# A change to a kernel

A Trainium2 kernel in raw Bass. Each change is traced through the code before it is run; then its result is given, and at the end why.

## The inputs

From the reference program:

~~~python
kernel_name = 'mk_adaln_attn_ffn_d1_seqx_r8_3b5f33'
~~~

The reference program's inputs, by name, type and shape:

~~~text
x: float32 [32, 128, 128]
cond_512: float32 [32, 64]
L0_cond_weight: float32 [128, 128]
L0_cond_bias: float32 [128]
L0_cond_affine_w: float32 [128, 64]
L0_cond_affine_b: float32 [128]
L0_attn_Wq: float32 [128, 1024]
L0_attn_Wk: float32 [128, 256]
L0_attn_Wv: float32 [128, 256]
L0_attn_Wpost: float32 [1024, 128]
L0_cond2_k_aff_w: float32 [128, 64]
L0_cond2_k_aff_b: float32 [128]
L0_cond2_k_w: float32 [128, 128]
L0_cond2_k_b: float32 [128]
L0_cond2_o_aff_w: float32 [128, 64]
L0_cond2_o_aff_b: float32 [128]
L0_cond2_o_w: float32 [128, 128]
L0_cond2_o_b: float32 [128]
L0_ffn_gate_w: float32 [8, 128]
L0_ffn_W1: float32 [8, 128, 128]
L0_ffn_b1: float32 [8, 128]
L0_ffn_W2: float32 [8, 128, 128]
L0_ffn_b2: float32 [8, 128]
~~~

## The kernel

This version passes the check below. Parts that the changes do not touch are left out, as marked.

~~~python
from contextlib import ExitStack
import numpy as np
import concourse.bass as bass
from concourse import mybir
F32 = mybir.dt.float32
BF16 = mybir.dt.bfloat16
I32 = mybir.dt.int32
ALU = mybir.AluOpType
ACT = mybir.ActivationFunctionType
AX = mybir.AxisListType
P = 128
BATCH = 32
TOKENS = BATCH * P
COND = 64
GROUPS, HPG, KEY = 4, 4, 64
HEADS = GROUPS * HPG
CHUNKS = HEADS * KEY // P
MH, MD = 16, 8
SHIFTS = MH // 2 + 1
EXPERTS = 8
CAP = int(1.25 * TOKENS / EXPERTS)
QUAD = 4
QUADS = BATCH // QUAD
CLAMP = 256.0
EPS = 1e-8
KEY_SCALE = 1.0 / KEY ** 0.5
MIX_SCALE = 1.0 / MD ** 0.5
LOOP_FROM, LOOP_TO = 4, BATCH - 2
def build(nc, xT, condT, aff_wT, aff_b, mod_wT, mod_b, wq, wk, wv, wpost, gate_wT,
          w1, b1T, w2, b2, out):
    ctx = ExitStack()
    with ctx:
        def sb(name, shape, dt=F32):
            return ctx.enter_context(nc.sbuf_tensor(name, shape, dt))
        def pb(name, shape, dt=F32):
            return ctx.enter_context(nc.psum_tensor(name, shape, dt))
        def sem(name):
            return ctx.enter_context(nc.semaphore(name))
        x_all = sb("x_all", [P, TOKENS])
        tok_all = sb("tok_all", [P, TOKENS])
        acc_all = sb("acc_all", [P, BATCH, P])
# ... lines 42 to 58 left out
        b2_rows = sb("b2_rows", [P, P // EXPERTS, P])
# ... lines 60 to 85 left out
        pair = sb("pair", [P, SHIFTS, P])
        score = sb("score", [P, MH, 2 * MH])
        h_max = sb("h_max", [P, MH])
        shifted = sb("shifted", [P, MH, MH])
        weight = sb("weight", [P, 2, MH, MH])
        h_den = sb("h_den", [P, MH])
        h_rden = sb("h_rden", [P, MH])
        mix_lo = sb("mix_lo", [P, MH // 2, P])
        mix_hi = sb("mix_hi", [P, MH // 2, P])
        mix_sum = sb("mix_sum", [P, P])
        mix = sb("mix", [P, P])
# ... lines 97 to 116 left out
        gatesT = sb("gatesT", [P, 2, P])
        w1_now = sb("w1_now", [P, P])
        b1_now = sb("b1_now", [P, 1])
        hT = sb("hT", [P, 2, QUAD * P])
        w2_run = sb("w2_run", [P, EXPERTS, P])
        gate_run = sb("gate_run", [P, EXPERTS, BATCH])
        bank_s = pb("bank_s", [P, HPG, P])
        bank_t = [pb(f"bank_t{i}", [P, HPG, P]) for i in range(2)]
        bank_a = [pb(f"bank_a{i}", [P, 512]) for i in range(2)]
        misc = [pb(f"misc{i}", [P, QUAD, P]) for i in range(3)]
        bank_e = [bank_s, misc[2]]
        bank_b = [bank_a[0], bank_a[1]]
        def att_bank(g):
            return bank_a[g % 2][:, 0:HPG * (KEY + 1)].rearrange("p (w e) -> p w e", e=KEY + 1)
        s_ld_mod, s_ld_modw, s_ld_x0, s_ld_x, s_ld_qkv = (sem("ld_mod"), sem("ld_modw"), sem("ld_x0"),
                                                         sem("ld_x"), sem("ld_qkv"))
        s_ld_post, s_ld_ffn = sem("ld_post"), sem("ld_ffn")
        s_out = sem("out_written")
        s_const, s_blank, s_zero = sem("const"), sem("blank"), sem("zero")
        s_style_mm, s_style, s_sq, s_power_mm = sem("style_mm"), sem("style"), sem("sq"), sem("power_mm")
        s_power, s_root, s_demod = sem("power"), sem("root"), sem("demod")
        s_xs, s_y_mm, s_y_raw, s_yT, s_xy = sem("xs"), sem("y_mm"), sem("y_raw"), sem("yT"), sem("xy")
        s_q_mm, s_q, s_kv_mm, s_k, s_v = sem("q_mm"), sem("q"), sem("kv_mm"), sem("k"), sem("v")
# ... lines 140 to 143 left out
        s_attT_mm, s_attT = sem("attT_mm"), sem("attT")
        s_post_mm, s_x1T, s_x1s, s_kx_mm, s_kxT = sem("post_mm"), sem("x1T"), sem("x1s"), sem("kx_mm"), sem("kxT")
        s_kxn_mm, s_kx2, s_x1n_mm, s_x1n = sem("kxn_mm"), sem("kx2"), sem("x1n_mm"), sem("x1n")
        s_pair, s_score, s_twice, s_mirror = sem("pair"), sem("score"), sem("twice"), sem("mirror")
        s_hmax, s_shifted, s_weight = sem("hmax"), sem("shifted"), sem("weight")
        s_hden, s_hrden, s_lo, s_hi = sem("hden"), sem("hrden"), sem("lo"), sem("hi")
        s_msum, s_mix, s_mixT_mm, s_mixT = sem("msum"), sem("mix"), sem("mixT_mm"), sem("mixT")
        s_o_mm, s_tok, s_tok_kept, s_log_mm, s_log = (sem("o_mm"), sem("tok"), sem("tok_kept"),
                                                      sem("log_mm"), sem("log"))
        s_rt, s_rt_exp, s_cnt_mm, s_gT_mm, s_gT = sem("rt"), sem("rt_exp"), sem("cnt_mm"), sem("gT_mm"), sem("gT")
        s_b2_mm, s_b2_copy, s_b2 = sem("b2_mm"), sem("b2_copy"), sem("b2")
        s_gate_now, s_w2_now, s_b1 = sem("gate_now"), sem("w2_now"), sem("b1")
        s_w1, s_h_mm, s_h, s_e_mm = sem("w1"), sem("h_mm"), sem("h"), sem("e_mm")
        s_e = sem("e")
        ROUTE_STEPS = {}
        def n(b):
            return b + 1
        def need(eng, s, v):
            if not (isinstance(v, int) and v <= 0):
                eng.wait_ge(s, v)
        def has(b):
            return not isinstance(b, int) or 0 <= b < BATCH
        def bank_users(bank, s):
            a, c, h, d = s + 1, s - 1, s - 2, s - 3
            return ((("q0", a, [(s_q, 2 * a + 1)]), ("q1", a, [(s_q, 2 * a + 2)]),
                     ("kv", a, [(s_v, n(a)), (s_k, 4 * n(a))]), ("y", a + 1, [(s_y_raw, n(a + 1))])),
                    (("att0", c, [(s_attT, 2 * c + 1)]), ("neg", s, [(s_neg, n(s))]), ("kx", c, [(s_kxT, n(c))]),
                     ("kxn", c, [(s_kx2, n(c))]), ("o", d, [(s_tok, n(d))])),
                    (("att1", c, [(s_attT, 2 * c + 2)]), ("post", c, [(s_x1T, n(c))]), ("mix", d, [(s_mixT, n(d))]),
                     ("x1n", c, [(s_x1n, n(c))]), ("log", d, [(s_log, n(d))])))[bank]
        def bank_free(eng, bank, s, use):
            now = bank_users(bank, s)
            at = [u[0] for u in now].index(use)
            for _, b, readers in (*reversed(now[:at]), *reversed(bank_users(bank, s - 1))):
                if has(b):
                    for sm, v in readers:
                        eng.wait_ge(sm, v)
                    return
        def slots(eng, slot):
            for s in range(-2, LOOP_FROM):
                slot(s, s % 2)
            with eng.Fori(LOOP_FROM // 2, LOOP_TO // 2) as two:
                slot(two * 2, 0)
                slot(two * 2 + 1, 1)
            for s in range(LOOP_TO, BATCH + 3):
                slot(s, s % 2)
        def col(b):
            return bass.ds(b * P, P)
        block = ctx.enter_context(nc.Block())
        @block.vector
        def _(dve):
            V = nc.vector
            V.memset(ones[:, :], 1.0).then_inc(s_zero, 1)
            V.memset(b2_rows[:, :, :], 0.0).then_inc(s_zero, 1)
            V.memset(k_pad[:, :, :, :, :], 0.0).then_inc(s_zero, 1)
            V.memset(v1[:, :, :, :], 1.0).then_inc(s_zero, 1)
            V.memset(row_max[:, :], 0.0).then_inc(s_zero, 1)
            dve.wait_ge(s_ld_modw, 16)
            V.tensor_tensor(modw_sq[:, :, :], modw_sb[:, :, :], modw_sb[:, :, :], ALU.mult).then_inc(s_sq, 1)
            dve.wait_ge(s_style, 3)
            V.tensor_tensor(style_sq[:, :, :], style[:, :, :], style[:, :, :], ALU.mult).then_inc(s_sq, 1)
            dve.wait_ge(s_power_mm, 1)
            V.tensor_scalar(power[:, :, :], misc[1][:, 0, 0:3 * BATCH].rearrange("p (m b) -> p m b", m=3),
                            EPS, None, ALU.add).then_inc(s_power, 1)
            dve.wait_ge(s_root, 1)
            V.reciprocal(inv_root[:, :, :], root[:, :, :]).then_inc(s_demod, 1)
            dve.wait_ge(s_demod, 1)
            V.tensor_tensor(newton[:, :, :], inv_root[:, :, :], inv_root[:, :, :], ALU.mult).then_inc(s_demod, 1)
            dve.wait_ge(s_demod, 2)
            V.tensor_tensor(newton[:, :, :], newton[:, :, :], power[:, :, :], ALU.mult).then_inc(s_demod, 1)
            dve.wait_ge(s_demod, 3)
            V.tensor_scalar(newton[:, :, :], newton[:, :, :], -0.5, 1.5, ALU.mult, ALU.add).then_inc(s_demod, 1)
            dve.wait_ge(s_demod, 4)
            V.tensor_tensor(demod[:, :, :], newton[:, :, :], inv_root[:, :, :], ALU.mult).then_inc(s_demod, 1)
            dve.wait_ge(s_zero, 5)
            def group_max(s, g):
                dve.wait_ge(s_s_mm, 4 * s + g + 1)
                need(dve, s_neg_mm, n(s - 1))
                V.tensor_reduce(row_max[:, HPG * g:HPG * (g + 1)], bank_s[:, :, :], AX.X,
                                ALU.max).then_inc(s_max, 1)
            def invert(s, g):
                dve.wait_ge(s_av_mm, 4 * s + g + 1)
                need(dve, s_att, 4 * s + g - 1)
                V.reciprocal(recip_den[:, g % 2, :].unsqueeze(2), att_bank(g)[:, :, KEY:KEY + 1]).then_inc(s_rden, 1)
            def normalise(s, g):
                need(dve, s_attT_mm, 2 * n(s - 1))
                dve.wait_ge(s_rden, 4 * s + g + 1)
                V.tensor_tensor(att[:, HPG * g:HPG * (g + 1), :], att_bank(g)[:, :, 0:KEY],
                                recip_den[:, g % 2, :].unsqueeze(2).to_broadcast([P, HPG, KEY]),
                                ALU.mult).then_inc(s_att, 1)
            def slot(s, j):
                a, c, h, d = s + 1, s - 1, s - 2, s - 3
                A, B, C, H, D = has(a), has(s), has(c), has(h), has(d)
# ... lines 237 to 239 left out
                if A:
                    dve.wait_ge(s_yT, n(a))
                    V.tensor_tensor(x_all[:, col(a)], x_all[:, col(a)], yT[:, :], ALU.add).then_inc(s_xy, 1)
                if D:
                    dve.wait_ge(s_weight, n(d))
                    need(dve, s_mix, n(d - 1))
                    V.tensor_tensor(mix_lo[:, :, :].rearrange("p r (h e) -> p r h e", e=MD),
                                    weight[:, jd, 0:MH // 2, :].unsqueeze(3).to_broadcast([P, MH // 2, MH, MD]),
                                    bass.AP(kx2, jd * 2 * P, [[4 * P, P], [MD, MH // 2], [MD, MH], [1, MD]]),
                                    ALU.mult).then_inc(s_lo, 1)
                if D:
                    V.tensor_reduce(h_den[:, :], weight[:, jd, :, :].rearrange("p r h -> p h r"), AX.X,
                                    ALU.add).then_inc(s_hden, 1)
                    dve.wait_ge(s_lo, 4 * d + 1)
                    V.tensor_tensor(mix_lo[:, 0:4, :], mix_lo[:, 0:4, :], mix_lo[:, 4:8, :], ALU.add).then_inc(s_lo, 1)
                if C:
                    dve.wait_ge(s_post_mm, n(c))
                    dve.wait_ge(s_xy, n(c))
                    need(dve, s_x1n_mm, n(c - 1))
                    need(dve, s_x1s, n(c - 1))
                    V.tensor_tensor(x1T[:, :], misc[2][:, 0, :], x_all[:, col(c)], ALU.add).then_inc(s_x1T, 1)
                if D:
                    dve.wait_ge(s_hden, n(d))
                    V.reciprocal(h_rden[:, :], h_den[:, :]).then_inc(s_hrden, 1)
                    dve.wait_ge(s_lo, 4 * d + 2)
                    V.tensor_tensor(mix_lo[:, 0:2, :], mix_lo[:, 0:2, :], mix_lo[:, 2:4, :], ALU.add).then_inc(s_lo, 1)
                    dve.wait_ge(s_lo, 4 * d + 3)
                    V.tensor_tensor(mix_lo[:, 0, :], mix_lo[:, 0, :], mix_lo[:, 1, :], ALU.add).then_inc(s_lo, 1)
                if D:
                    dve.wait_ge(s_lo, 4 * d + 4)
                    dve.wait_ge(s_hi, 4 * d + 4)
                    V.tensor_tensor(mix_sum[:, :], mix_lo[:, 0, :], mix_hi[:, 0, :], ALU.add).then_inc(s_msum, 1)
                    dve.wait_ge(s_hrden, n(d))
                    dve.wait_ge(s_msum, n(d))
                    need(dve, s_mixT_mm, n(d - 1))
                    V.tensor_tensor(mix[:, :].rearrange("p (h e) -> p h e", e=MD),
                                    mix_sum[:, :].rearrange("p (h e) -> p h e", e=MD),
                                    h_rden[:, :].unsqueeze(2).to_broadcast([P, MH, MD]), ALU.mult).then_inc(s_mix, 1)
                if H:
                    dve.wait_ge(s_pair, n(h))
                    need(dve, s_shifted, n(h - 1))
                    V.tensor_reduce(score[:, 0:SHIFTS, 0:MH], pair[:, :, :].rearrange("p r (h e) -> p r h e", e=MD),
                                    AX.X, ALU.add).then_inc(s_score, 1)
                if H:
                    dve.wait_ge(s_score, n(h))
                    V.tensor_copy(score[:, 1:MH // 2, MH:2 * MH], score[:, 1:MH // 2, 0:MH]).then_inc(s_twice, 1)
                if H:
                    dve.wait_ge(s_twice, n(h))
                    top = MH // 2 - 1
                    V.tensor_copy(score[:, SHIFTS:MH, 0:MH],
                                  bass.AP(score, top * (2 * MH - 1) + MH,
                                          [[2 * MH * MH, P], [-(2 * MH - 1), top], [1, MH]])).then_inc(s_mirror, 1)
                if H:
                    dve.wait_ge(s_mirror, n(h))
                    V.tensor_reduce(h_max[:, :], score[:, :, 0:MH].rearrange("p r h -> p h r"), AX.X,
                                    ALU.max).then_inc(s_hmax, 1)
                if H:
                    dve.wait_ge(s_hmax, n(h))
                    need(dve, s_weight, n(h - 1))
                    V.tensor_tensor(shifted[:, :, :], score[:, :, 0:MH],
                                    h_max[:, :].unsqueeze(1).to_broadcast([P, MH, MH]),
                                    ALU.subtract).then_inc(s_shifted, 1)
                if A:
                    dve.wait_ge(s_k, 4 * n(a))
                    need(dve, s_s_mm, 4 * n(a - 2))
                    V.tensor_copy(k16[:, ja, :, :, :], k_pad[:, ja, :, :, :]).then_inc(s_k16, 1)
                if B:
                    invert(s, 0)
                if B:
                    normalise(s, 0)
                if B:
# ... lines 311 to 323 left out
                if has(a + 1):
                    dve.wait_ge(s_y_raw, n(a + 1))
                    need(dve, s_kv_mm, n(a))
                    need(dve, s_xy, n(a))
                    V.tensor_scalar(yT[:, :], y_raw[:, :], CLAMP, -CLAMP, ALU.min, ALU.max).then_inc(s_yT, 1)
                if B:
                    invert(s, 3)
# ... lines 331 to 334 left out
            def step(ins):
                steps[0] += 1
                ins.then_inc(s_rt, 1)
                dve.wait_ge(s_rt, steps[0])
                return steps[0]
            def over_e(t):
                return t[:, :].unsqueeze(2).to_broadcast([P, BATCH, EXPERTS])
            def over_t(t):
                return t[:, :].unsqueeze(1).to_broadcast([P, BATCH, EXPERTS])
            def first_largest(src, dst):
                step(V.tensor_reduce(r_max[:, :], src[:, :, :], AX.X, ALU.max))
                step(V.tensor_tensor(cand[:, :, :], src[:, :, :], over_e(r_max), ALU.is_equal))
                step(V.tensor_tensor(cand[:, :, :], cand[:, :, :], over_t(rank8), ALU.mult))
                step(V.tensor_reduce(r_key[:, :], cand[:, :, :], AX.X, ALU.max))
                step(V.tensor_tensor(dst[:, :, :], over_t(rank8), over_e(r_key), ALU.is_equal))
# ... lines 350 to 377 left out
            step(V.tensor_tensor(t88[:, :, :], index8[:, :].unsqueeze(2).to_broadcast(wide),
                                 place[:, :].unsqueeze(1).to_broadcast(wide), ALU.is_equal))
            step(V.tensor_tensor(t88[:, :, :], t88[:, :, :], index8[:, :].unsqueeze(1).to_broadcast(wide), ALU.mult))
            step(V.tensor_reduce(order_f[:, :], t88[:, :, :], AX.X, ALU.add))
            ROUTE_STEPS["order"] = step(V.tensor_copy(order[:, :], order_f[:, :]))
            step(V.tensor_reduce(kept[:, :], keep[:, :], AX.X, ALU.add))
            step(V.tensor_scalar(n_run[:, 0:1], kept[:, :], 2.0, None, ALU.max))
            ROUTE_STEPS["n"] = step(V.tensor_scalar(n_run[:, 1:2], kept[:, :], -1.0, 1.0, ALU.add, ALU.max))
            V.memset(r_key[:, :], 0.0).then_inc(s_e, 2 * QUAD)
            runs = dve.value_load(n_run[0:1, 0:1], min_val=2, max_val=EXPERTS - 1)
            dve.wait_ge(s_b2, QUADS)
            with dve.Fori(0, runs) as k:
                with dve.Fori(0, QUADS // 2) as two:
                    q = two * 2
                    for i in range(2):
                        dve.wait_ge(s_gate_now, k + 1)
                        dve.wait_ge(s_e_mm, k * QUADS + q + i + 1)
                        for t in range(QUAD):
                            tile = (q + i) * QUAD + t
                            row = acc_all[:, bass.ds(tile, 1), :].rearrange("p a f -> p (a f)")
                            gate = gate_run[:, :, :].rearrange("p k t -> p (k t)")[:, bass.ds(k * BATCH + tile, 1)]
                            V.scalar_tensor_tensor(out=row, in0=bank_e[i][:, t, :], scalar=gate, in1=row,
                                                   op0=ALU.mult, op1=ALU.add).then_inc(s_e, 1)
        @block.sync
        def _(sp):
# ... lines 403 to 406 left out
            half = TOKENS // 2
            sp.dma_start(x_all[:, 0:QUAD * P], xT[:, 0:QUAD * P]).then_inc(s_ld_x0, 16)
            sp.dma_start(wk_sb[:, :], wk).then_inc(s_ld_qkv, 16)
            sp.dma_start(wv_sb[:, :], wv).then_inc(s_ld_qkv, 16)
            sp.dma_start(wq_sb[:, :], wq).then_inc(s_ld_qkv, 16)
            sp.dma_start(x_all[:, QUAD * P:half], xT[:, QUAD * P:half]).then_inc(s_ld_x, 16)
            sp.dma_start(x_all[:, half:TOKENS], xT[:, half:TOKENS]).then_inc(s_ld_x, 16)
            sp.dma_start(wpost_sb[:, :, :], wpost.rearrange("(c k) n -> k c n", k=P)).then_inc(s_ld_post, 16)
            sp.dma_start(gate_sb[:, :], gate_wT).then_inc(s_ld_post, 16)
# ... lines 416 to 419 left out
            for i in range(P // EXPERTS):
                sp.dma_start(b2_rows[i * EXPERTS:(i + 1) * EXPERTS, i, :], b2).then_inc(s_ld_ffn, 16)
            sp.wait_ge(s_rt, ROUTE_STEPS["n"])
            before_last = sp.value_load(n_run[0:1, 1:2], min_val=1, max_val=EXPERTS - 1)
            for q in range(QUADS):
                sp.wait_ge(s_e, before_last * (QUADS * QUAD) + (q + 3) * QUAD)
                sp.dma_start(out[q * QUAD * P:(q + 1) * QUAD * P, :].rearrange("(t p) c -> p t c", p=P),
                             acc_all[:, q * QUAD:(q + 1) * QUAD, :]).then_inc(s_out, 16)
            sp.wait_ge(s_out, 16 * QUADS)
        @block.tensor
        def _(pe):
# ... lines 431 to 444 left out
            def scores(s, j, g):
                need(pe, s_max, 4 * s + g)
                for i in range(2):
                    last = mm(bank_s[:, 2 * i:2 * i + 2, :], q16[:, j, 2 * g + i, :],
                              k16[:, j, g, :, :], start=(i == 0), stop=True, skip_group_check=True)
                last.then_inc(s_s_mm, 1)
            def scores_t(s, j, g):
                need(pe, s_prob, 4 * s + g - 1)
                for par in range(2):
                    mm(bank_t[g % 2][:, par:HPG:2, :], k_pad[:, j, g, par, :],
                       qT[:, j, 2 * g:2 * g + 2, :], start=(par == 0), stop=False, skip_group_check=True)
                for w in range(HPG):
                    last = mm(bank_t[g % 2][:, w, :], pick[:, HPG * g + w, :], neg_max[:, :],
                              start=False, stop=True, skip_group_check=True)
                last.then_inc(s_t_mm, 1)
            def attend(s, j, g):
                pe.wait_ge(s_prob, 4 * s + g + 1)
                need(pe, s_att, 4 * s + g - 1)
                for w in range(HPG):
                    last = mm(att_bank(g)[:, w, :], prob[:, g % 2, w, :], v1[:, j, g, :],
                              start=(w == 0), stop=True, skip_group_check=True)
                last.then_inc(s_av_mm, 1)
            def queries(b, half):
                for c in range(4 * half, 4 * half + 4):
                    last = mm(misc[0][:, c % 4, :], wq_sb[:, c * P:(c + 1) * P], yT[:, :],
                              start=(c % 4 == 0), stop=True, skip_group_check=True)
                last.then_inc(s_q_mm, 1)
            def att_transpose(b, half):
                pe.wait_ge(s_att, 4 * b + 2 * half + 2)
                for c in range(4 * half, 4 * half + 4):
                    last = nc.tensor.transpose(misc[1 + half][:, c % 4, :],
                                               att[:, 2 * c:2 * c + 2, :].rearrange("p h e -> p (h e)"),
                                               ident[:, :])
                last.then_inc(s_attT_mm, 1)
            def slot(s, j):
                a, c, h, d = s + 1, s - 1, s - 2, s - 3
                A, B, C, H, D = has(a), has(s), has(c), has(h), has(d)
# ... lines 482 to 511 left out
                if C:
                    bank_free(pe, 1, s, "kx")
                    pe.wait_ge(s_x1s, n(c))
                    mm(misc[1][:, 0, :], modw_sb[:, 1, :], x1s[:, :], start=True, stop=True).then_inc(s_kx_mm, 1)
                if B:
                    scores_t(s, j, 1)
# ... lines 518 to 520 left out
                if D:
                    bank_free(pe, 2, s, "mix")
                    pe.wait_ge(s_mix, n(d))
                    nc.tensor.transpose(misc[2][:, 0, :], mix[:, :], ident[:, :]).then_inc(s_mixT_mm, 1)
                if A:
                    bank_free(pe, 0, s, "kv")
# ... lines 527 to 536 left out
                if D:
                    bank_free(pe, 1, s, "o")
                    pe.wait_ge(s_mixT, n(d))
                    mm(misc[1][:, 0, :], modw_sb[:, 2, :], mixT[:, :], start=True, stop=True).then_inc(s_o_mm, 1)
                if B:
                    scores_t(s, j, 2)
# ... lines 543 to 556 left out
                if has(a + 1):
                    bank_free(pe, 0, s, "y")
                    pe.wait_ge(s_xs, n(a + 1))
                    mm(misc[0][:, 0, :], modw_sb[:, 0, :], xs[:, j, :], start=True, stop=True).then_inc(s_y_mm, 1)
                if B:
                    attend(s, j, 3)
                if D:
                    bank_free(pe, 2, s, "log")
                    pe.wait_ge(s_tok, n(d))
                    mm(misc[2][:, 0, 0:EXPERTS], tokT[:, :], gate_sb[:, :], start=True, stop=True).then_inc(s_log_mm, 1)
            slots(pe, slot)
            pe.wait_ge(s_log, BATCH)
            pe.wait_ge(s_rt, ROUTE_STEPS["count"])
            mm(misc[0][:, 0, 0:EXPERTS], ones[:, :], count[:, :], start=True, stop=True).then_inc(s_cnt_mm, 1)
            pe.wait_ge(s_rt, ROUTE_STEPS["gates"])
            for i in range(2):
                src = gates[:, i * 16:(i + 1) * 16, :].rearrange("p t e -> p (t e)")
                last = nc.tensor.transpose(misc[1][:, i, :], src, ident[:, :])
            last.then_inc(s_gT_mm, 1)
            pe.wait_ge(s_gT, 1)
            pe.wait_ge(s_ld_ffn, 16 * (3 + P // EXPERTS))
            for q in range(QUADS):
                need(pe, s_b2_copy, q - len(bank_b) + 1)
                i = q * QUAD
                mm(bank_b[q % len(bank_b)][:, :], gatesT[:, i // 16, :],
                   b2_rows[:, i % 16:i % 16 + QUAD, :].rearrange("p t f -> p (t f)"),
                   start=True, stop=True).then_inc(s_b2_mm, 1)
            def hidden(q, i):
                mm(bank_t[i][:, :, :], w1_now[:, :], tok_all[:, bass.ds(q * QUAD * P, QUAD * P)],
                   start=True, stop=True).then_inc(s_h_mm, 1)
            def output(k, q, i):
                pe.wait_ge(s_w2_now, k + 1)
                pe.wait_ge(s_h, k * QUADS + q + 1)
                pe.wait_ge(s_e, (k * QUADS + q + 1) * QUAD)
                for t in range(QUAD):
                    last = mm(bank_e[i][:, t, :], hT[:, i, t * P:(t + 1) * P],
                              w2_run[:, bass.ds(k, 1), :].rearrange("p a f -> p (a f)"),
                              start=(t == 0), stop=True, skip_group_check=True)
                last.then_inc(s_e_mm, 1)
            pe.wait_ge(s_tok_kept, BATCH)
            pe.wait_ge(s_rt, ROUTE_STEPS["n"])
            runs = pe.value_load(n_run[0:1, 0:1], min_val=2, max_val=EXPERTS - 1)
            pe.wait_ge(s_w1, 1)
            hidden(0, 0)
            hidden(1, 1)
            with pe.Fori(0, runs) as k:
                with pe.Fori(0, QUADS // 2 - 1) as two:
                    for i in range(2):
                        output(k, two * 2 + i, i)
                        hidden(two * 2 + (2 + i), i)
                for i in range(2):
                    output(k, QUADS - 2 + i, i)
                pe.wait_ge(s_w1, k + 2)
                for i in range(2):
                    hidden(i, i)
        @block.scalar
        def _(act):
            def f(out_, in_, func=ACT.Copy, **kw):
                return nc.scalar.activation(out_, in_, func, **kw)
# ... lines 616 to 618 left out
            for m in range(3):
                f(style[:, m, :], misc[0][:, 0, m * BATCH:(m + 1) * BATCH], ACT.Identity,
                  bias=affb_sb[:, m:m + 1], scale=gains[m]).then_inc(s_style, 1)
            act.wait_ge(s_power, 1)
            f(root[:, :, :], power[:, :, :], ACT.Sqrt).then_inc(s_root, 1)
            act.wait_ge(s_demod, 5)
            act.wait_ge(s_zero, 5)
            def exp_scores(s, g):
                act.wait_ge(s_t_mm, 4 * s + g + 1)
                need(act, s_av_mm, 4 * s + g - 1)
                f(prob[:, g % 2, :, :], bank_t[g % 2][:, :, :], ACT.Exp, scale=KEY_SCALE).then_inc(s_prob, 1)
            def copy_q(b, j, half):
                act.wait_ge(s_q_mm, 2 * b + half + 1)
                need(act, s_t_mm, 4 * n(b - 2))
                need(act, s_q16, n(b - 2))
                f(qT[:, j, 4 * half:4 * half + 4, :], misc[0][:, :, :]).then_inc(s_q, 1)
            def copy_att(b, half):
                need(act, s_post_mm, n(b - 1))
                act.wait_ge(s_attT_mm, 2 * b + half + 1)
                f(attT[:, 4 * half:4 * half + 4, :], misc[1 + half][:, :, :]).then_inc(s_attT, 1)
            def slot(s, j):
                a, c, h, d = s + 1, s - 1, s - 2, s - 3
                A, B, C, H, D = has(a), has(s), has(c), has(h), has(d)
                ja, jc, jh, jd = 1 - j, 1 - j, j, 1 - j
                if C:
                    copy_att(c, 0)
                    copy_att(c, 1)
                if A:
                    copy_q(a, ja, 0)
                if B:
                    act.wait_ge(s_neg_mm, n(s))
                    need(act, s_t_mm, 4 * n(s - 1))
                    f(neg_max[:, :], misc[1][:, 0, :], scale=-1.0).then_inc(s_neg, 1)
                if C:
                    act.wait_ge(s_x1T, n(c))
                    need(act, s_kx_mm, n(c - 1))
                    act.wait_ge(s_demod, 5)
                    f(x1s[:, :], x1T[:, :], scale=style[:, 1, bass.ds(c, 1)]).then_inc(s_x1s, 1)
                if B:
                    exp_scores(s, 0)
                if A:
                    copy_q(a, ja, 1)
                if C:
                    act.wait_ge(s_kx_mm, n(c))
                    need(act, s_kxn_mm, n(c - 1))
                    act.wait_ge(s_demod, 5)
                    f(kxT[:, :], misc[1][:, 0, :], ACT.Identity, scale=demod[:, 1, bass.ds(c, 1)],
                      bias=modb_sb[:, 1:2]).then_inc(s_kxT, 1)
                if B:
                    exp_scores(s, 1)
                if C:
# ... lines 670 to 672 left out
                    f(kx2[:, jc, :].rearrange("p (r f) -> p r f", r=2),
                      misc[1][:, 0:1, :].to_broadcast([P, 2, P])).then_inc(s_kx2, 1)
                if D:
                    act.wait_ge(s_mixT_mm, n(d))
                    need(act, s_o_mm, n(d - 1))
                    act.wait_ge(s_style, 3)
                    f(mixT[:, :], misc[2][:, 0, :], scale=style[:, 2, bass.ds(d, 1)]).then_inc(s_mixT, 1)
                if A:
                    act.wait_ge(s_kv_mm, n(a))
                    need(act, s_t_mm, 4 * n(a - 2))
                    need(act, s_k16, n(a - 2))
                    for src in range(2):
                        for par in range(2):
                            f(k_pad[par * KEY:(par + 1) * KEY, ja, src:GROUPS:2, par, :],
                              misc[0][src * KEY:(src + 1) * KEY, 0:2, :]).then_inc(s_k, 1)
                if A:
                    act.wait_ge(s_q, 2 * n(a))
                    need(act, s_s_mm, 4 * n(a - 2))
                    f(q16[:, ja, :, :], qT[:, ja, :, :]).then_inc(s_q16, 1)
                if H:
                    act.wait_ge(s_shifted, n(h))
                    need(act, s_mix, n(h - 2))
                    need(act, s_hi, 4 * n(h - 2))
                    f(weight[:, jh, :, :], shifted[:, :, :], ACT.Exp, scale=MIX_SCALE).then_inc(s_weight, 1)
                if A:
                    need(act, s_av_mm, 4 * n(a - 2))
                    f(v1[:, ja, :, 0:KEY],
                      misc[0][:, 2:4, :].rearrange("p a (g e) -> p (a g) e", e=KEY)).then_inc(s_v, 1)
                if B:
                    exp_scores(s, 2)
                if C:
                    act.wait_ge(s_x1n_mm, n(c))
                    act.wait_ge(s_zero, 5)
                    f(acc_all[:, bass.ds(c, 1), :].rearrange("p a f -> p (a f)"),
                      misc[2][:, 0, :]).then_inc(s_x1n, 1)
                if D:
                    act.wait_ge(s_o_mm, n(d))
                    need(act, s_log_mm, n(d - 1))
                    need(act, s_tok_kept, n(d - 1))
                    act.wait_ge(s_demod, 5)
                    f(tokT[:, :], misc[1][:, 0, :], ACT.Identity, scale=demod[:, 2, bass.ds(d, 1)],
                      bias=modb_sb[:, 2:3]).then_inc(s_tok, 1)
                if B:
                    exp_scores(s, 3)
                if has(a + 1):
                    act.wait_ge(s_y_mm, n(a + 1))
                    need(act, s_yT, n(a))
                    act.wait_ge(s_demod, 5)
                    f(y_raw[:, :], misc[0][:, 0, :], ACT.Identity, scale=demod[:, 0, bass.ds(a + 1, 1)],
                      bias=modb_sb[:, 0:1]).then_inc(s_y_raw, 1)
# ... lines 723 to 728 left out
            act.wait_ge(s_rt, ROUTE_STEPS["exp"])
            f(gates[:, :, :], rest[:, :, :], ACT.Exp).then_inc(s_rt_exp, 1)
            act.wait_ge(s_gT_mm, 1)
            f(gatesT[:, :, :], misc[1][:, 0:2, :]).then_inc(s_gT, 1)
            def set_expert(k, e):
                f(gate_run[:, bass.ds(k, 1), :].rearrange("p a t -> p (a t)"),
                  gates[:, :, bass.ds(e, 1)].rearrange("p t a -> p (t a)")).then_inc(s_gate_now, 1)
                f(w2_run[:, bass.ds(k, 1), :], w2_sb[:, bass.ds(e, 1), :]).then_inc(s_w2_now, 1)
            def set_hidden(e):
                f(b1_now[:, :], b1_sb[:, bass.ds(e, 1)]).then_inc(s_b1, 1)
                f(w1_now[:, :], w1_sb[:, bass.ds(e, 1), :].rearrange("p a f -> p (a f)")).then_inc(s_w1, 1)
            def relu(count, i):
                act.wait_ge(s_h_mm, count)
                f(hT[:, i, :], bank_t[i][:, :, :].rearrange("p t f -> p (t f)"), ACT.Relu,
                  bias=b1_now[:, :]).then_inc(s_h, 1)
            for q in range(QUADS):
                act.wait_ge(s_x1T, BATCH)
                act.wait_ge(s_b2_mm, q + 1)
                f(x_all[:, q * QUAD * P:(q + 1) * QUAD * P], bank_b[q % len(bank_b)][:, :]).then_inc(s_b2_copy, 1)
            act.wait_ge(s_ld_ffn, 16 * (3 + P // EXPERTS))
            act.wait_ge(s_rt, ROUTE_STEPS["n"])
            e = act.value_load(order[0:1, 0:1], min_val=0, max_val=EXPERTS - 1)
            set_hidden(e)
            set_expert(0, e)
            runs = act.value_load(n_run[0:1, 0:1], min_val=2, max_val=EXPERTS - 1)
            act.wait_ge(s_b1, 1)
            for i in range(2):
                relu(i + 1, i)
            with act.Fori(0, runs) as k:
                e = act.value_load(order[0:1, bass.ds(k + 1, 1)], min_val=0, max_val=EXPERTS - 1)
                set_expert(k + 1, e)
                with act.Fori(0, QUADS // 2 - 1) as two:
                    for i in range(2):
                        relu(k * QUADS + two * 2 + (3 + i), i)
                act.wait_ge(s_h, k * QUADS + QUADS)
                act.wait_ge(s_b2, QUADS)
                set_hidden(e)
                act.wait_ge(s_b1, k + 2)
                for i in range(2):
                    relu(k * QUADS + (QUADS + 1 + i), i)
        @block.gpsimd
        def _(pool):
            G = nc.gpsimd
            G.memset(ident[:, :], 0.0).then_inc(s_blank, 1)
            G.memset(pick[:, :, :], 0.0).then_inc(s_blank, 1)
            pool.wait_ge(s_blank, 2)
            G.affine_select(out=ident[:, :], in_=ident[:, :], compare_op=ALU.not_equal, fill=1.0, base=0,
                            pattern=[[-1, P]], channel_multiplier=1).then_inc(s_const, 1)
            G.affine_select(out=pick[:, :, :], in_=pick[:, :, :], compare_op=ALU.not_equal, fill=1.0, base=0,
                            pattern=[[-1, HEADS], [0, P]], channel_multiplier=1).then_inc(s_const, 1)
            pool.wait_ge(s_style, 3)
            def slot(s, j):
                a, c, h, d = s + 1, s - 1, s - 2, s - 3
                A, B, C, H, D = has(a), has(s), has(c), has(h), has(d)
                ja, jc, jh, jd = 1 - j, 1 - j, j, 1 - j
                def xs_of(b, jb):
                    need(pool, s_y_mm, n(b - 2))
                    pool.wait_ge(s_style, 3)
                    G.tensor_tensor(xs[:, jb, :], x_all[:, col(b)],
                                    style[:, 0, bass.ds(b, 1)].to_broadcast([P, P]), ALU.mult).then_inc(s_xs, 1)
                if D:
                    pool.wait_ge(s_weight, n(d))
                    need(pool, s_msum, n(d - 1))
                    G.tensor_tensor(mix_hi[:, :, :].rearrange("p r (h e) -> p r h e", e=MD),
                                    weight[:, jd, MH // 2:MH, :].unsqueeze(3).to_broadcast([P, MH // 2, MH, MD]),
                                    bass.AP(kx2, jd * 2 * P + MD * MH // 2,
                                            [[4 * P, P], [MD, MH // 2], [MD, MH], [1, MD]]),
                                    ALU.mult).then_inc(s_hi, 1)
                    for i, r in enumerate((4, 2, 1)):
                        pool.wait_ge(s_hi, 4 * d + i + 1)
                        G.tensor_tensor(mix_hi[:, 0:r, :], mix_hi[:, 0:r, :], mix_hi[:, r:2 * r, :],
                                        ALU.add).then_inc(s_hi, 1)
                if C:
                    pool.wait_ge(s_kx2, n(c))
                    need(pool, s_score, n(c - 1))
                    G.tensor_tensor(pair[:, :, :],
                                    bass.AP(kx2, jc * 2 * P, [[4 * P, P], [0, SHIFTS], [1, P]]),
                                    bass.AP(kx2, jc * 2 * P, [[4 * P, P], [MD, SHIFTS], [1, P]]),
                                    ALU.mult).then_inc(s_pair, 1)
                if isinstance(s, int) and s == -2:
                    pool.wait_ge(s_ld_x0, 16)
                if isinstance(s, int) and s + 2 == QUAD:
                    pool.wait_ge(s_ld_x, 32)
                if has(s + 2):
                    xs_of(s + 2, j)
                if D:
                    pool.wait_ge(s_tok, n(d))
                    pool.wait_ge(s_ld_x0, 16)
                    G.tensor_copy(tok_all[:, col(d)], tokT[:, :]).then_inc(s_tok_kept, 1)
                if isinstance(s, int) and s == 0:
                    for e in range(EXPERTS):
                        G.memset(index8[:, e:e + 1], float(e))
                        last = G.memset(rank8[:, e:e + 1], float(EXPERTS - e))
                    last.then_inc(s_const, 1)
            slots(pool, slot)
            for q in range(QUADS):
                pool.wait_ge(s_x1n, BATCH)
                pool.wait_ge(s_b2_copy, q + 1)
                t = acc_all[:, q * QUAD:(q + 1) * QUAD, :].rearrange("p t f -> p (t f)")
                G.tensor_tensor(t, t, x_all[:, q * QUAD * P:(q + 1) * QUAD * P], ALU.add).then_inc(s_b2, 1)
_INS = ("xT", "condT", "aff_wT", "aff_b", "mod_wT", "mod_b", "wq", "wk", "wv", "wpost", "gate_wT",
        "w1", "b1T", "w2", "b2")
def kernel(x, cond_512, L0_cond_weight, L0_cond_bias, L0_cond_affine_w, L0_cond_affine_b, L0_attn_Wq,
           L0_attn_Wk, L0_attn_Wv, L0_attn_Wpost, L0_cond2_k_aff_w, L0_cond2_k_aff_b, L0_cond2_k_w,
           L0_cond2_k_b, L0_cond2_o_aff_w, L0_cond2_o_aff_b, L0_cond2_o_w, L0_cond2_o_b, L0_ffn_gate_w,
           L0_ffn_W1, L0_ffn_b1, L0_ffn_W2, L0_ffn_b2):
    import concourse.bacc as bacc
    from concourse.bass_utils import run_bass_kernel_spmd
    arrays = {
        "xT": np.asarray(x).reshape(TOKENS, P).T,
        "condT": np.asarray(cond_512).T,
        "aff_wT": np.stack([np.asarray(w).T for w in (L0_cond_affine_w, L0_cond2_k_aff_w, L0_cond2_o_aff_w)], 1),
        "aff_b": np.stack([np.asarray(w) for w in (L0_cond_affine_b, L0_cond2_k_aff_b, L0_cond2_o_aff_b)], 1),
        "mod_wT": np.stack([np.asarray(w).T for w in (L0_cond_weight, L0_cond2_k_w, L0_cond2_o_w)], 1),
        "mod_b": np.stack([np.asarray(w) for w in (L0_cond_bias, L0_cond2_k_b, L0_cond2_o_b)], 1),
        "wq": L0_attn_Wq, "wk": L0_attn_Wk, "wv": L0_attn_Wv, "wpost": L0_attn_Wpost,
        "gate_wT": np.asarray(L0_ffn_gate_w).T,
        "w1": L0_ffn_W1, "b1T": np.asarray(L0_ffn_b1).T, "w2": L0_ffn_W2, "b2": L0_ffn_b2,
    }
    arrays = {k: np.ascontiguousarray(v) for k, v in arrays.items()}
    nc = bacc.Bacc("TRN2", target_bir_lowering=False, num_devices=1)
    ins = [nc.dram_tensor(f"in_{k}", arrays[k].shape, mybir.dt.from_np(arrays[k].dtype),
                          kind="ExternalInput").ap() for k in _INS]
    out = nc.dram_tensor("out", (TOKENS, P), F32, kind="ExternalOutput").ap()
    build(nc, *ins, out)
    result = run_bass_kernel_spmd(nc, [{f"in_{k}": arrays[k] for k in _INS}], core_ids=[0])
    return result.results[0]["out"].reshape(BATCH, P, P)
~~~

## The check

Each version is built for the chip and then run in the instruction-level simulator with its race detector on. The run must end, and the outputs must be finite and agree with the reference within bounds. A version can fail by a data race, a semaphore race, a deadlock, NaN or inf, wrong values, a read of memory that it has not written, or a refusal by the build. The simulator fills memory that was never written with NaN and refuses most reads of bytes that still belong to an earlier tile.

## Change 1, to the kernel above

~~~diff
--- before.py
+++ after.py
@@ -125,7 +125,7 @@
         bank_a = [pb(f"bank_a{i}", [P, 512]) for i in range(2)]
         misc = [pb(f"misc{i}", [P, QUAD, P]) for i in range(3)]
         bank_e = [bank_s, misc[2]]
-        bank_b = [bank_a[0], bank_a[1]]
+        bank_b = [b[:, :].rearrange("p (t f) -> p t f", f=P) for b in bank_a] + [b[:, :, :] for b in bank_t]
         def att_bank(g):
             return bank_a[g % 2][:, 0:HPG * (KEY + 1)].rearrange("p (w e) -> p w e", e=KEY + 1)
         s_ld_mod, s_ld_modw, s_ld_x0, s_ld_x, s_ld_qkv = (sem("ld_mod"), sem("ld_modw"), sem("ld_x0"),
@@ -151,7 +151,7 @@
         s_o_mm, s_tok, s_tok_kept, s_log_mm, s_log = (sem("o_mm"), sem("tok"), sem("tok_kept"),
                                                       sem("log_mm"), sem("log"))
         s_rt, s_rt_exp, s_cnt_mm, s_gT_mm, s_gT = sem("rt"), sem("rt_exp"), sem("cnt_mm"), sem("gT_mm"), sem("gT")
-        s_b2_mm, s_b2_copy, s_b2 = sem("b2_mm"), sem("b2_copy"), sem("b2")
+        s_b2_mm, s_b2 = sem("b2_mm"), sem("b2")
         s_gate_now, s_w2_now, s_b1 = sem("gate_now"), sem("w2_now"), sem("b1")
         s_w1, s_h_mm, s_h, s_e_mm = sem("w1"), sem("h_mm"), sem("h"), sem("e_mm")
         s_e = sem("e")
@@ -187,6 +187,8 @@
                 slot(two * 2 + 1, 1)
             for s in range(LOOP_TO, BATCH + 3):
                 slot(s, s % 2)
+        def late(s):
+            return isinstance(s, int) and s >= BATCH
         def col(b):
             return bass.ds(b * P, P)
         block = ctx.enter_context(nc.Block())
@@ -265,40 +267,48 @@
                     V.tensor_tensor(mix_lo[:, 0:2, :], mix_lo[:, 0:2, :], mix_lo[:, 2:4, :], ALU.add).then_inc(s_lo, 1)
                     dve.wait_ge(s_lo, 4 * d + 3)
                     V.tensor_tensor(mix_lo[:, 0, :], mix_lo[:, 0, :], mix_lo[:, 1, :], ALU.add).then_inc(s_lo, 1)
-                if D:
-                    dve.wait_ge(s_lo, 4 * d + 4)
-                    dve.wait_ge(s_hi, 4 * d + 4)
-                    V.tensor_tensor(mix_sum[:, :], mix_lo[:, 0, :], mix_hi[:, 0, :], ALU.add).then_inc(s_msum, 1)
-                    dve.wait_ge(s_hrden, n(d))
-                    dve.wait_ge(s_msum, n(d))
-                    need(dve, s_mixT_mm, n(d - 1))
-                    V.tensor_tensor(mix[:, :].rearrange("p (h e) -> p h e", e=MD),
-                                    mix_sum[:, :].rearrange("p (h e) -> p h e", e=MD),
-                                    h_rden[:, :].unsqueeze(2).to_broadcast([P, MH, MD]), ALU.mult).then_inc(s_mix, 1)
-                if H:
-                    dve.wait_ge(s_pair, n(h))
-                    need(dve, s_shifted, n(h - 1))
-                    V.tensor_reduce(score[:, 0:SHIFTS, 0:MH], pair[:, :, :].rearrange("p r (h e) -> p r h e", e=MD),
-                                    AX.X, ALU.add).then_inc(s_score, 1)
-                if H:
-                    dve.wait_ge(s_score, n(h))
-                    V.tensor_copy(score[:, 1:MH // 2, MH:2 * MH], score[:, 1:MH // 2, 0:MH]).then_inc(s_twice, 1)
-                if H:
-                    dve.wait_ge(s_twice, n(h))
-                    top = MH // 2 - 1
-                    V.tensor_copy(score[:, SHIFTS:MH, 0:MH],
-                                  bass.AP(score, top * (2 * MH - 1) + MH,
-                                          [[2 * MH * MH, P], [-(2 * MH - 1), top], [1, MH]])).then_inc(s_mirror, 1)
-                if H:
-                    dve.wait_ge(s_mirror, n(h))
-                    V.tensor_reduce(h_max[:, :], score[:, :, 0:MH].rearrange("p r h -> p h r"), AX.X,
-                                    ALU.max).then_inc(s_hmax, 1)
-                if H:
-                    dve.wait_ge(s_hmax, n(h))
-                    need(dve, s_weight, n(h - 1))
-                    V.tensor_tensor(shifted[:, :, :], score[:, :, 0:MH],
-                                    h_max[:, :].unsqueeze(1).to_broadcast([P, MH, MH]),
-                                    ALU.subtract).then_inc(s_shifted, 1)
+                def mixed():
+                    if D:
+                        dve.wait_ge(s_lo, 4 * d + 4)
+                        dve.wait_ge(s_hi, 4 * d + 4)
+                        V.tensor_tensor(mix_sum[:, :], mix_lo[:, 0, :], mix_hi[:, 0, :], ALU.add).then_inc(s_msum, 1)
+                        dve.wait_ge(s_hrden, n(d))
+                        dve.wait_ge(s_msum, n(d))
+                        need(dve, s_mixT_mm, n(d - 1))
+                        V.tensor_tensor(mix[:, :].rearrange("p (h e) -> p h e", e=MD),
+                                        mix_sum[:, :].rearrange("p (h e) -> p h e", e=MD),
+                                        h_rden[:, :].unsqueeze(2).to_broadcast([P, MH, MD]), ALU.mult).then_inc(s_mix, 1)
+                def head_scores():
+                    if H:
+                        dve.wait_ge(s_pair, n(h))
+                        need(dve, s_shifted, n(h - 1))
+                        V.tensor_reduce(score[:, 0:SHIFTS, 0:MH], pair[:, :, :].rearrange("p r (h e) -> p r h e", e=MD),
+                                        AX.X, ALU.add).then_inc(s_score, 1)
+                    if H:
+                        dve.wait_ge(s_score, n(h))
+                        V.tensor_copy(score[:, 1:MH // 2, MH:2 * MH], score[:, 1:MH // 2, 0:MH]).then_inc(s_twice, 1)
+                    if H:
+                        dve.wait_ge(s_twice, n(h))
+                        top = MH // 2 - 1
+                        V.tensor_copy(score[:, SHIFTS:MH, 0:MH],
+                                      bass.AP(score, top * (2 * MH - 1) + MH,
+                                              [[2 * MH * MH, P], [-(2 * MH - 1), top], [1, MH]])).then_inc(s_mirror, 1)
+                    if H:
+                        dve.wait_ge(s_mirror, n(h))
+                        V.tensor_reduce(h_max[:, :], score[:, :, 0:MH].rearrange("p r h -> p h r"), AX.X,
+                                        ALU.max).then_inc(s_hmax, 1)
+                    if H:
+                        dve.wait_ge(s_hmax, n(h))
+                        need(dve, s_weight, n(h - 1))
+                        V.tensor_tensor(shifted[:, :, :], score[:, :, 0:MH],
+                                        h_max[:, :].unsqueeze(1).to_broadcast([P, MH, MH]),
+                                        ALU.subtract).then_inc(s_shifted, 1)
+                if late(s):
+                    head_scores()
+                    mixed()
+                else:
+                    mixed()
+                    head_scores()
                 if A:
                     dve.wait_ge(s_k, 4 * n(a))
                     need(dve, s_s_mm, 4 * n(a - 2))
@@ -385,6 +395,10 @@
             ROUTE_STEPS["n"] = step(V.tensor_scalar(n_run[:, 1:2], kept[:, :], -1.0, 1.0, ALU.add, ALU.max))
             V.memset(r_key[:, :], 0.0).then_inc(s_e, 2 * QUAD)
             runs = dve.value_load(n_run[0:1, 0:1], min_val=2, max_val=EXPERTS - 1)
+            for q in range(QUADS):
+                dve.wait_ge(s_b2_mm, q + 1)
+                t = acc_all[:, q * QUAD:(q + 1) * QUAD, :]
+                V.tensor_tensor(t, t, bank_b[q % len(bank_b)], ALU.add).then_inc(s_b2, 1)
             dve.wait_ge(s_b2, QUADS)
             with dve.Fori(0, runs) as k:
                 with dve.Fori(0, QUADS // 2) as two:
@@ -576,10 +590,10 @@
             pe.wait_ge(s_gT, 1)
             pe.wait_ge(s_ld_ffn, 16 * (3 + P // EXPERTS))
             for q in range(QUADS):
-                need(pe, s_b2_copy, q - len(bank_b) + 1)
+                need(pe, s_b2, q - len(bank_b) + 1)
                 i = q * QUAD
-                mm(bank_b[q % len(bank_b)][:, :], gatesT[:, i // 16, :],
-                   b2_rows[:, i % 16:i % 16 + QUAD, :].rearrange("p t f -> p (t f)"),
+                mm(bank_b[q % len(bank_b)], gatesT[:, i // 16, :],
+                   b2_rows[:, i % 16:i % 16 + QUAD, :],
                    start=True, stop=True).then_inc(s_b2_mm, 1)
             def hidden(q, i):
                 mm(bank_t[i][:, :, :], w1_now[:, :], tok_all[:, bass.ds(q * QUAD * P, QUAD * P)],
@@ -597,6 +611,7 @@
             pe.wait_ge(s_rt, ROUTE_STEPS["n"])
             runs = pe.value_load(n_run[0:1, 0:1], min_val=2, max_val=EXPERTS - 1)
             pe.wait_ge(s_w1, 1)
+            pe.wait_ge(s_b2, QUADS)
             hidden(0, 0)
             hidden(1, 1)
             with pe.Fori(0, runs) as k:
@@ -640,6 +655,14 @@
                 a, c, h, d = s + 1, s - 1, s - 2, s - 3
                 A, B, C, H, D = has(a), has(s), has(c), has(h), has(d)
                 ja, jc, jh, jd = 1 - j, 1 - j, j, 1 - j
+                def head_weights():
+                    if H:
+                        act.wait_ge(s_shifted, n(h))
+                        need(act, s_mix, n(h - 2))
+                        need(act, s_hi, 4 * n(h - 2))
+                        f(weight[:, jh, :, :], shifted[:, :, :], ACT.Exp, scale=MIX_SCALE).then_inc(s_weight, 1)
+                if late(s):
+                    head_weights()
                 if C:
                     copy_att(c, 0)
                     copy_att(c, 1)
@@ -689,11 +712,8 @@
                     act.wait_ge(s_q, 2 * n(a))
                     need(act, s_s_mm, 4 * n(a - 2))
                     f(q16[:, ja, :, :], qT[:, ja, :, :]).then_inc(s_q16, 1)
-                if H:
-                    act.wait_ge(s_shifted, n(h))
-                    need(act, s_mix, n(h - 2))
-                    need(act, s_hi, 4 * n(h - 2))
-                    f(weight[:, jh, :, :], shifted[:, :, :], ACT.Exp, scale=MIX_SCALE).then_inc(s_weight, 1)
+                if not late(s):
+                    head_weights()
                 if A:
                     need(act, s_av_mm, 4 * n(a - 2))
                     f(v1[:, ja, :, 0:KEY],
@@ -741,10 +761,6 @@
                 act.wait_ge(s_h_mm, count)
                 f(hT[:, i, :], bank_t[i][:, :, :].rearrange("p t f -> p (t f)"), ACT.Relu,
                   bias=b1_now[:, :]).then_inc(s_h, 1)
-            for q in range(QUADS):
-                act.wait_ge(s_x1T, BATCH)
-                act.wait_ge(s_b2_mm, q + 1)
-                f(x_all[:, q * QUAD * P:(q + 1) * QUAD * P], bank_b[q % len(bank_b)][:, :]).then_inc(s_b2_copy, 1)
             act.wait_ge(s_ld_ffn, 16 * (3 + P // EXPERTS))
             act.wait_ge(s_rt, ROUTE_STEPS["n"])
             e = act.value_load(order[0:1, 0:1], min_val=0, max_val=EXPERTS - 1)
@@ -761,7 +777,7 @@
                     for i in range(2):
                         relu(k * QUADS + two * 2 + (3 + i), i)
                 act.wait_ge(s_h, k * QUADS + QUADS)
-                act.wait_ge(s_b2, QUADS)
+                act.wait_ge(s_demod, 5)
                 set_hidden(e)
                 act.wait_ge(s_b1, k + 2)
                 for i in range(2):
@@ -821,11 +837,6 @@
                         last = G.memset(rank8[:, e:e + 1], float(EXPERTS - e))
                     last.then_inc(s_const, 1)
             slots(pool, slot)
-            for q in range(QUADS):
-                pool.wait_ge(s_x1n, BATCH)
-                pool.wait_ge(s_b2_copy, q + 1)
-                t = acc_all[:, q * QUAD:(q + 1) * QUAD, :].rearrange("p t f -> p (t f)")
-                G.tensor_tensor(t, t, x_all[:, q * QUAD * P:(q + 1) * QUAD * P], ALU.add).then_inc(s_b2, 1)
 _INS = ("xT", "condT", "aff_wT", "aff_b", "mod_wT", "mod_b", "wq", "wk", "wv", "wpost", "gate_wT",
         "w1", "b1T", "w2", "b2")
 def kernel(x, cond_512, L0_cond_weight, L0_cond_bias, L0_cond_affine_w, L0_cond_affine_b, L0_attn_Wq,
~~~

### Trace

**Step 1. The hunks, in order.**
- `bank_b`: two 2-D banks become four 3-D views, over `bank_a[0]`, `bank_a[1]`, `bank_t[0]`, `bank_t[1]`.
- `s_b2_copy` is removed.
- `late(s)` is new: true for a Python int `s >= 32`.
- DVE slot: `mixed()` and `head_scores()` wrap the old blocks. Late slots run `head_scores()` first.
- DVE tail: eight adds `acc_all += bank_b[q % 4]`, waiting on `s_b2_mm` and incrementing `s_b2`.
- PE b2 loop: the wait is now on `s_b2`, with 3-D operands.
- PE: `wait_ge(s_b2, QUADS)` before `hidden(0, 0)`.
- ACT slot: `head_weights()` goes to the slot's start when late, else it stays in its old place.
- ACT tail: the bank_b → `x_all` copies are removed. In the run loop the wait on `s_b2` becomes one on `s_demod`.
- Pool tail: the adds are removed.

**Step 2. Shapes and legality of the b2 adds.** `t` is [128, 4, 128], and every `bank_b` view is [128, 4, 128], 2048 bytes per partition, one bank. `b2_rows[:, i % 16:i % 16 + 4, :]` has 512 columns, with starts 0, 4, 8, 12 used twice. The DVE add has one PSUM input, which the Trainium skill's PSUM page allows (at most one tensor input from PSUM). The output is fp32 in SBUF. The operands are legal.

**Step 3. Are the four banks free at q = 0..3?** `need(pe, s_b2, q - 3)` emits nothing there. The last reader of `bank_t` is `exp_scores`. `attend` has `pe.wait_ge(s_prob, 4 * s + g + 1)`, which reaches 128 at s = 31, g = 3. The last reader of `bank_a` is `normalise`, and `att_transpose(31, 1)` waits `s_att` 128. Both waits precede the b2 matmuls on PE. At q = 4, `bank_a[0]` waits `s_b2 >= 1`. At q = 7, `bank_t[1]` waits `s_b2 >= 4`. The refills are ordered.

**Step 4. Did DVE lose the wait on `acc_all`?** Pool's removed block carried `wait_ge(s_x1n, BATCH)`, and DVE has no such line in the new loop. In PE slot 32, `bank_free(pe, 2, 32, "log")` walks back to x1n with c = 31 and waits `s_x1n >= 32`. The b2 matmuls come later on PE, and DVE waits on `s_b2_mm`. The chain ACT → PE → DVE orders write before read.

**Step 5. Other removed waits.** ACT's `s_x1T` wait guarded only the overwrite of `x_all`, which is gone. `s_b2` in ACT's run loop guarded neither `w1_now` nor `b1_now`. Before `set_hidden(e)`, `s_h >= 8k + 8` shows that hidden matmuls up to count 8k + 8 and their relus have ended. `hidden(0, 0)` overwrites `bank_t[0]` after `s_b2 >= 8`, hence after the DVE reads at q = 2 and 6. DVE's own `wait_ge(s_b2, QUADS)` covers the read of `acc_all` in the run loop. `s_b2` has one incrementing engine. Nothing fails here.

**Step 6. Can the b2 tail block?** PE at q = 4 waits for DVE's first add, which comes after all routing steps. PE's count matmul and gate transposes are issued before that point. DVE's memset of `r_key` gives `s_e` 8 before the adds. The routing lines are partly left out, but every PE product printed for them precedes the b2 loop. No cycle shows.

**Step 7. ACT slot 31.** `late(31)` is false. ACT begins with `copy_att(30, 0)` and `copy_att(30, 1)`, and the weights for h = 29 come much later in the slot. The order is the old one. The same holds for the `Fori` slots, where `s` is not an int, and for s = 30.

**Step 8. ACT slot 32, the first late slot.** a = 33, s = 32 is out of range, c = 31, h = 30, d = 29, so C, H and D are true. ACT now begins with `head_weights()`:
- `act.wait_ge(s_shifted, n(h))` waits for 31.
- `need(act, s_mix, n(28))` waits for 29.
- `need(act, s_hi, 4 * n(28))` waits for 116.

Only afterwards come `copy_att(31, 0)` and `copy_att(31, 1)`, which raise `s_attT` to 63 and 64. Who supplies `s_shifted` 31, and does that supplier need those copies?

**Step 9. DVE slot 32.** `s_shifted` is incremented only in `head_scores()`, once per h. Its 31st increment (h = 30) is in DVE slot 32. `late(32)` puts it ahead of `mixed()`, but the x1T block is outside both functions and still above them:
`if C: dve.wait_ge(s_post_mm, n(c))`, with n(31) = 32, followed by the add into `x1T`.
DVE queue order in the slot is: mix_lo, h_den, x1T (waiting `s_post_mm >= 32`), h_rden and the lo folds, then `head_scores()`. A wait holds everything behind it on that engine's stream. `s_shifted` therefore stays at 30 until `s_post_mm` is 32.

**Step 10. PE and the 32nd post matmul.** Its call is among the left-out lines. `bank_users` places it: bank 2, `("post", c, ...)` directly after `("att1", c, [(s_attT, 2 * c + 2)])`. For s = 32 that entry gives `s_attT >= 64`. The data dependence alone says the same. Post for batch 31 consumes `attT`, which ACT writes only in `copy_att(31, ...)`. Those writes are printed, and they stand in ACT slot 32 behind `head_weights()`. `copy_att` itself waits `need(act, s_post_mm, n(30))`, which is 31, so the copies for batch 31 wait for the post of batch 30, not for that of batch 31.

**Step 11. The ring.**
- ACT waits `s_shifted` 31, before `copy_att(31)`.
- DVE waits `s_post_mm` 32, before `head_scores()` of h = 30.
- PE waits `s_attT` 64, before post of 31.

`s_attT` is 62 at this point, after slot 31's copies for batch 30. No other engine increments any of the three. In the old order ACT ran `copy_att` first, so post, x1T and then shifted could follow. The hoist on ACT closes the ring.

**Step 12. Late slots after that.** At s = 33, c = 32 makes C false and the ring would be absent. At s = 34, H is false. Only slot 32 holds the fault, and every run passes through it.

**Step 13. Weighing.** The b2 rework traces clean. Its riskiest access, the DVE read of `acc_all`, is closed by PE's wait `s_x1n >= 32`. The late reordering makes ACT, DVE and PE wait on each other in slot 32 on every schedule, before the b2 tail is reached. The call of post is among the left-out lines, and its place is fixed by the table and by its operand. The forecast is a deadlock.

Verdict before the run: it deadlocks (chance of passing: 3 in 100).

### Result

The version deadlocked.

~~~text
DeadlockException: Deadlock detected!
simulate(): machine quiescent with 37 timeline(s) still parked — deadlock:
  Core 0: PE waits for ACT, ACT waits for DVE, DVE waits for PE.
  The program has branches, so an instruction said to be still to come may never run.
  Core 0: PE is stuck at I-2174 (Matmult, kernel.py:517): attT (Sem140) is 62 and must be >= 64. ACT I-3032 (Activation, kernel.py:630) would add 1, but comes 3 instructions after I-3028, where ACT is stuck; 1 more instruction would add to it.
  Core 0: ACT is stuck at I-3028 (EventSemaphore, just before kernel.py:630): shifted (Sem155) is 3
~~~

## Trying a fix

Steps 8 to 11 found this ring. The message puts PE on attT, 62 where 64 is required, and ACT on shifted at I-3028, its value cut after 3. The repair lets both `copy_att` calls precede the late `head_weights()`; moving only that call keeps the early weights.

~~~diff
--- before.py
+++ after.py
@@ -662,9 +662,9 @@
                         need(act, s_hi, 4 * n(h - 2))
                         f(weight[:, jh, :, :], shifted[:, :, :], ACT.Exp, scale=MIX_SCALE).then_inc(s_weight, 1)
+                if C:
+                    copy_att(c, 0)
+                    copy_att(c, 1)
                 if late(s):
                     head_weights()
-                if C:
-                    copy_att(c, 0)
-                    copy_att(c, 1)
                 if A:
                     copy_q(a, ja, 0)
~~~

In slot 32 ACT raises attT to 64 first, so the post product, x1T and shifted can follow before ACT waits for 31. The pair product for h = 30 rests on kx2 from slot 31, and slot 33 has no copies to hold back. The left-out `kx2` and post waits could hide another dependence, and the deadlock came before the b2 tail ran. Its traced order is sound, so a pass is likely. Chance of passing: 88 in 100.

The patched version passed the check.

The run confirms that letting both copies go first ends the deadlock, and the outputs agree with the reference; the patched version was not run on a chip. The patch cures the fault. In slot 32 the exp of the weights gives up its place ahead of the copies for batch 31, but still stands earlier in ACT's stream than before the change; slot 33 has no copies and keeps the full hoist. On DVE, late `head_scores()` above the x1T block is another place the code shows, untested. No run tested the b2 hunks alone.

## Why change 1 failed

The rule comes from the code: each engine takes its stream in order, so a wait holds everything behind it, including work that the awaited engine needs. In the passing kernel ACT copied first and reached the exp of the weights later in the slot, so post, x1T and the shifted scores could follow. A chip would hang too: the waits can never be met, and the Trainium skill's page on debugging hangs lists unsatisfiable semaphore waits as a cause.

The trace in hindsight. Steps 8 to 11 decided it, and the message bears out their ring. One detail of step 9 is off: its queue order puts all the lo folds after x1T, but the first fold, `mix_lo[:, 0:4, :]` plus `mix_lo[:, 4:8, :]`, stands before x1T; this does not touch the ring. Step 10 rested on the left-out post call, placed by `bank_users` and the operand; the Matmult stuck on attT supports that placing. Step 12's remark that C is false at s = 33 holds, and it is why the patched version changes ACT's order in slot 32 alone. The failing run did not reach the b2 rework of steps 2 to 6; the patched version passed with it, which supports those steps in the simulator only. Step 6 also leaned on left-out routing lines.

To carry over. When work is moved earlier in one engine's stream, list the waits that stand before its producer on the other engine, and check that none of them needs, directly or through a further engine, what the moved wait now holds back. Do this for each slot in which the new condition is true, starting with the first.
